# A change to a kernel

A Trainium2 kernel in raw Bass. Each change is traced through the code before it is run; then its result is given, and at the end why.

## The inputs

From the reference program:

~~~python
kernel_name = 'mk_vit_tower_d2_tok_img768_r4_accd10'
~~~

The reference program's inputs, by name, type and shape:

~~~text
x: float32 [4, 3, 224, 224]
L0_tok_conv_w: float32 [192, 3, 4, 4]
L0_tok_conv_b: float32 [192]
L0_tok_k_w: float32 [96, 192]
L0_tok_k_b: float32 [96]
L0_tok_v_w: float32 [96, 192]
L0_tok_v_b: float32 [96]
L0_tok_q_w: float32 [96, 192]
L0_tok_q_b: float32 [96]
L0_tok_proj_w: float32 [192, 96]
L0_tok_proj_b: float32 [192]
L0_attn_Wq: float32 [192, 64]
L0_attn_Wk: float32 [192, 64]
L0_attn_Wv: float32 [192, 192]
L0_attn_Wf: float32 [192, 64]
L0_attn_bf: float32 [64]
L0_attn_Wo: float32 [192, 192]
L0_attn_gamma: float32 [192]
L0_attn_beta: float32 [192]
L0_ffn_w1: float32 [192, 96]
L0_ffn_b1: float32 [96]
L0_ffn_w2: float32 [96, 8]
L0_ffn_b2: float32 [8]
L0_ffn_down_w: float32 [8, 192, 256]
L0_ffn_down_b: float32 [8, 256]
L0_ffn_up_w: float32 [8, 256, 192]
L0_ffn_gamma: float32 [192]
L0_ffn_beta: float32 [192]
L1_attn_w_qkv: float32 [576, 192]
L1_attn_w_proj: float32 [192, 192]
L1_attn_b_proj: float32 [192]
L1_ffn_w_in: float32 [1024, 192]
L1_ffn_g_in: float32 [192]
L1_ffn_w_out: float32 [192, 512]
L1_ffn_g_out: float32 [512]
~~~

## The kernel

This version passes the check below. Parts that the changes do not touch are left out, as marked.

~~~python
from contextlib import ExitStack
import concourse.bass as bass
from concourse import mybir
F32 = mybir.dt.float32
F32R = mybir.dt.float32r
BF16 = mybir.dt.bfloat16
U32 = mybir.dt.uint32
I32 = mybir.dt.int32
ACT = mybir.ActivationFunctionType
ALU = mybir.AluOpType
AX = mybir.AxisListType
B = 4
TOK = 3136
D = 192
KC = 96
T = 112
TPI = TOK // T
NT = B * TPI
CH = 448
TPC = CH // T
CPI = TOK // CH
NC = B * CPI
X1 = 49
LO = 64
# ... lines 25 to 39 left out
HID = 256
# ... lines 41 to 44 left out
    def sb(name, shape, dt=F32):
        return ctx.enter_context(nc.sbuf_tensor(name, shape, dt))
# ... lines 47 to 54 left out
def mixer_phase(nc, ins, h, bns, eye, held):
    with ExitStack() as ctx:
        sb, ps, sem = allocator(nc, ctx, held)
# ... lines 58 to 67 left out
        xq = sb("xq", [X1, TOK])
# ... lines 69 to 87 left out
        w_in = sem("w_in")
# ... lines 89 to 99 left out
        y_out = sem("y_out")
# ... lines 101 to 122 left out
        def _(sp):
# ... lines 124 to 127 left out
            sp.dma_start(projb[:], ins["projb"]).then_inc(w_in, 16)
            sp.dma_start(e48[:], ins["e48"]).then_inc(w_in, 16)
            sp.dma_start(eye[:], ins["eye"]).then_inc(w_in, 16)
            sp.dma_start(xq[:, 0:CH], ins["xT"][0][:, 0:CH]).then_inc(xq_first, 16)
            for b in range(B):
# ... lines 133 to 136 left out
                sp.dma_start(x32[0:X1, 0:KEYS_A], ins["xT"][b][:, 0:KEYS_A]).then_inc(x_in, 16)
                sp.dma_start(x32[LO:XS, 0:KEYS_B], ins["xT"][b][:, KEYS_A:TOK]).then_inc(x_in, 16)
# ... lines 139 to 144 left out
                sp.dma_start(xq[:, first:TOK], ins["xT"][b][:, first:TOK]).then_inc(xq_in, 16)
        @block.gpsimd
        def _(pool):
# ... lines 148 to 161 left out
            for g in range(NC):
                pool.wait_ge(y_out, g + 1)
# ... lines 164 to 172 left out
        def _(act):
            def slots(g):
# ... lines 175 to 189 left out
                nc.scalar.copy(oT[:], pout[:, 0:CH]).then_inc(o_out, 1)
            act.wait_ge(x_in, 32)
            nc.scalar.copy(xh[0][:], x32[:]).then_inc(x_split, 1)
# ... lines 193 to 197 left out
        def _(pe):
            pe.wait_ge(w_in, 16 * 7)
# ... lines 200 to 213 left out
            def first_scores(g, b, u, depth=1):
                q, half, block = units[u]
                rows = slice(half * LO, half * LO + X1)
# ... lines 217 to 238 left out
            def slot_scores(g, b, j, half, passes=(0, 0, 0), run=lambda half: half):
# ... lines 240 to 244 left out
                for n, (x, y) in enumerate(((xh, yh), (xl, yh), (xh, yl))):
# ... lines 246 to 251 left out
                    for i in (1 - half, half) if j < SLOTS - 1 else (0,):
                        rows = slice(i * LO, i * LO + X1)
# ... lines 254 to 278 left out
            def chunk(g, b, nxt, after, first=False):
# ... lines 280 to 292 left out
                for j in range(SLOTS):
# ... lines 294 to 308 left out
                    if j == SHIFT_SLOT and nxt is not None:
                        if after is not None:
                            pe.wait_ge(y_out, g + 3)
# ... lines 312 to 325 left out
            pe.wait_ge(y_out, 2)
# ... lines 327 to 340 left out
        def _(dve):
            dve.wait_ge(w_in, 16 * 7)
# ... lines 343 to 355 left out
            def take_y(g):
# ... lines 357 to 359 left out
                nc.vector.tensor_copy(ynext[:], pmisc[0:XS, 0:CH]).then_inc(y_out, 1)
# ... lines 361 to 436 left out
def finish_stats(nc, name, bns, mean, rstd, vtok, eps, held=(), own=None):
    with ExitStack() as ctx:
        sb, ps, sem = allocator(nc, ctx, own)
# ... lines 440 to 442 left out
        done = sem(f"stats_{name}")
# ... lines 444 to 457 left out
        def _(dve):
            nc.vector.tensor_tensor(mean[:], bns[:, :, 1], bns[:, :, 4], ALU.add).then_inc(done, 1)
            nc.vector.tensor_tensor(dif[:], bns[:, :, 1], bns[:, :, 4], ALU.subtract).then_inc(done, 1)
            nc.vector.tensor_tensor(var[:], bns[:, :, 2], bns[:, :, 5], ALU.add).then_inc(done, 1)
            dve.wait_ge(done, 3)
            nc.vector.tensor_scalar(mean[:], mean[:], 0.5, None, ALU.mult).then_inc(done, 1)
            nc.vector.scalar_tensor_tensor(dif[:], dif[:], D / 4, dif[:], ALU.mult, ALU.mult).then_inc(done, 1)
            dve.wait_ge(done, 5)
            nc.vector.tensor_tensor(var[:], var[:], dif[:], ALU.add).then_inc(done, 1)
            dve.wait_ge(done, 6)
            nc.vector.tensor_scalar(vtok[:], var[:], 1.0 / D, None, ALU.mult).then_inc(done, 1)
            dve.wait_ge(done, 7)
            nc.vector.tensor_scalar(var[:], vtok[:], eps, None, ALU.add).then_inc(ready, 1)
            count = [7]
            def link(ins):
                count[0] = count[0] + 1
                ins.then_inc(done, 1)
                dve.wait_ge(done, count[0])
# ... lines 476 to 478 left out
def attend_route_phase(nc, ins, h, bns, mean, rstd, minus, eye, held, gate, slot, shift, tile_e, tile_r, down,
# ... lines 480 to 484 left out
    with ExitStack() as ctx:
        sb, ps, sem = allocator(nc, ctx, held)
# ... lines 487 to 527 left out
        before = sb("before_in3", [T, T])
# ... lines 529 to 542 left out
        which = sb("which3", [T, TPC, E], U32)
# ... lines 544 to 561 left out
        pqk = ps("pqk2", [128, 512])
# ... lines 563 to 573 left out
        S = {n: sem(f"{n}_2") for n in names}
# ... lines 575 to 584 left out
        def _(sp):
            sp.dma_start(wx[:], ins["wx"]).then_inc(S["wx_in"], 16)
            for dst, name in ((bff, "bff"), (gam, "gam2"),
                              (bet, "bet2"), (sgn, "sgn"), (mask, "mask")):
                sp.dma_start(dst[:], ins[name]).then_inc(S["w_in"], 16)
            sp.dma_start(wo[:], ins["wo2"]).then_inc(S["w_in"], 16)
            for dst, name in ((w1[:], "w1"), (b1[:], "b1"), (w2[:], "w2"), (before[:], "before"),
                              (number[:], "number"), (region[:], "region"), (steps[:], "steps")):
                sp.dma_start(dst, ins[name]).then_inc(R["w_in"], 16)
# ... lines 594 to 663 left out
        def _(pe):
            pe.wait_ge(S["w_in"], 16 * 6)
# ... lines 666 to 683 left out
            def project(g):
# ... lines 685 to 687 left out
                for dst, cols, done in ((pff, slice(128, 256), "ff_mm"), (pqk, slice(0, 128), "qk_mm")):
# ... lines 689 to 692 left out
                    mm.then_inc(S[done], 1)
# ... lines 694 to 715 left out
            def attend(g, tiles):
# ... lines 717 to 723 left out
                elif g:
                    pe.wait_ge(S["h_out"], g)
# ... lines 726 to 795 left out
            pe.wait_ge(R["w_in"], 16 * NR)
# ... lines 797 to 829 left out
        def _(act):
            nc.scalar.preload_act_table_set("natural_log_exp_and_others")
            act.wait_ge(S["minus_out"], 1)
            def normalise(g, tiles):
                if 0 in tiles and g >= 2:
                    act.wait_ge(S["xtr_mm"], g - 1)
                for q in tiles:
                    t = g * TPC + q
                    ac = nc.scalar.activation(xn[g % 2][:, q, 0:D], h[:, t, :], ACT.Identity, bias=minus[:, t:t + 1],
                                              scale=rstd[:, t:t + 1])
                if TPC - 1 in tiles:
                    ac.then_inc(S["xn_half"], 1)
                    act.wait_ge(S["xn_half"], g + 1)
                    nc.scalar.copy(xn[g % 2][:, :, D:256], xn[g % 2][:, :, 128:D]).then_inc(S["xn_ready"], 1)
            def normalise_route(r, tiles):
# ... lines 845 to 849 left out
                for q in tiles:
                    t = r * TPC + q
                    ac = nc.scalar.activation(x[:, q, 0:D], h[:, t, :], ACT.Identity, bias=minus[:, t:t + 1],
                                              scale=rstd[:, t:t + 1])
                if TPC - 1 in tiles:
                    ac.then_inc(R["half_out"], 1)
                    act.wait_ge(R["half_out"], r + 1)
                    nc.scalar.copy(x[:, :, D:256], x[:, :, 128:D]).then_inc(R["xr_ready"], 1)
            def take_r(r):
                act.wait_ge(R["rtr_mm"], r + 1)
                nc.scalar.copy(xrT[:, :, :], ptr[0:KC, :, 0:CH]).then_inc(R["rT_out"], 1)
            def take_hidden(r):
                nc.scalar.preload_act_table(ACT.Gelu)
                act.wait_ge(R["r1_mm"], r + 1)
                nc.scalar.activation(r1[0:KC], prt, ACT.Gelu, bias=b1[:]).then_inc(R["r1_out"], 1)
# ... lines 865 to 868 left out
            def take_n(g):
                act.wait_ge(S["ntr_mm"], g + 1)
                nc.scalar.copy(nT[:, :, :], ptr[0:KC, :, 0:CH]).then_inc(S["nT_out"], 1)
            def gate(g):
                act.wait_ge(S["gate_in"], g + 1)
                nc.scalar.activation(gates[:], gates[:], ACT.Exp, scale=-1.0).then_inc(S["gate_out"], 1)
# ... lines 875 to 883 left out
            def decay(g):
                act.wait_ge(S["cum_out"], g + 1)
                nc.scalar.activation(dec[:], cum[:], ACT.Exp, scale=sgn[:]).then_inc(S["dec_out"], 1)
# ... lines 887 to 891 left out
            def high_x(g):
                act.wait_ge(S["xtr_mm"], g + 1)
                nc.scalar.copy(xh[:, :, :], ptr[:, :, 0:CH]).then_inc(S["xH_out"], 1)
            def states(g, tiles):
                for q in tiles:
                    act.wait_ge(S["st_mm"], g * TPC + q + 1)
                    nc.scalar.copy(snap[:, (q + 1) % TPC, :], pst[:, 0:V1]).then_inc(S["snap_out"], 1)
            def high(half):
                act.wait_ge(down_in[half], 16)
                nc.scalar.copy(down[:, :, half, :], down[:, :, 2 + half, :].bitcast(F32)).then_inc(R["high"], 1)
            normalise(0, range(TPC))
            act.wait_ge(S["wx_in"], 16)
            nc.scalar.copy(wxh[:], wx[:]).then_inc(S["wx_high"], 1)
# ... lines 905 to 953 left out
        def _(dve):
            nc.vector.scalar_tensor_tensor(minus[:], mean[:], -1.0, rstd[:], ALU.mult, ALU.mult).then_inc(
                S["minus_out"], 1)
            dve.wait_ge(S["w_in"], 16 * 6)
# ... lines 958 to 1002 left out
            def elu_in(g):
                dve.wait_ge(S["qk_mm"], g + 1)
                nc.vector.tensor_scalar(elu[:], pqk[:, 0:CH], 0.0, None, ALU.min).then_inc(S["elu_in"], 1)
# ... lines 1006 to 1013 left out
            def elu_out(g):
                dve.wait_ge(S["elu_out"], g + 1)
                nc.vector.scalar_tensor_tensor(elu[:], pqk[:, 0:CH], 0.0, elu[:], ALU.max, ALU.add).then_inc(S["dvec"], 1)
# ... lines 1017 to 1025 left out
            def add_out(g, r):
# ... lines 1027 to 1033 left out
                tt.then_inc(S["h_out" if r else "h_half"], 1)
            def take_stats(g):
                dve.wait_ge(S["h_out"], g + 1)
# ... lines 1037 to 1090 left out
            def split_low(half):
                rows = slice(0, 64 if half == 1 else 128)
# ... lines 1093 to 1128 left out
            dve.wait_ge(R["w_in"], 16 * NR)
# ... lines 1130 to 1177 left out
        sb, ps, sem = allocator(nc, ctx)
# ... lines 1179 to 1195 left out
def tile_phase(nc, ins, eye, down, slot, place, shift, tile_e, tile_r, rows_in, rows_out, held):
    with ExitStack() as ctx:
        sb, ps, sem = allocator(nc, ctx)
# ... lines 1199 to 1213 left out
        py = [ps(f"py3_{i}", [T, 2, 512]) for i in range(2)]
        names = ("w_in", "xtr_mm", "xT_out", "xL_out", "down_mm", "z_out", "zl_out", "up_mm", "y_out", "dvec", "high", "split")
        S = {n: sem(f"{n}_3b") for n in names}
# ... lines 1217 to 1232 left out
        def _(sp):
            sp.dma_start(downb[:], ins["downb"]).then_inc(S["w_in"], 16)
            def rows(ap, t):
                r0 = sp.value_load(tile_r[0:1, bass.ds(t, 1)], min_val=0, max_val=ROWS - CH)
                return ap[bass.ds(r0, CH)].rearrange("(p q) d -> p (q d)", p=T)
            def load(t, i):
                src = rows(rows_in, t)
                if after(t, 2):
                    sp.wait_ge(S["w_in"], 16)
                    sp.wait_ge(S["xtr_mm"], t - 1)
                sp.dma_start(xb[i][:].rearrange("p q d -> p (q d)"), src).then_inc(x_in[i], 16)
            def load_down(t, i):
                e = sp.value_load(tile_e[0:1, bass.ds(t, 1)], min_val=0, max_val=E - 1)
                src = down[:].bitcast(F32)[:, bass.ds(e, 1)].rearrange("p e w d -> p (e w d)")
                if after(t, 2):
                    sp.wait_ge(S["w_in"], 16)
# ... lines 1249 to 1267 left out
        def _(pe):
# ... lines 1269 to 1290 left out
            def up(t, i):
# ... lines 1292 to 1295 left out
                if not isinstance(t, int) or t >= 2:
                    pe.wait_ge(S["y_out"], 2 * t - 2)
                for q in range(TPC):
# ... lines 1299 to 1304 left out
                    if q % 2 == 1:
                        mm.then_inc(S["up_mm"], 1)
# ... lines 1307 to 1316 left out
        def _(act):
            nc.scalar.preload_act_table(ACT.Gelu)
            act.wait_ge(S["w_in"], 16)
            def take_x(t, i):
# ... lines 1321 to 1323 left out
                nc.scalar.copy(xth[i][:, :, :], ptr[:, :, 0:CH]).then_inc(S["xT_out"], 1)
            def gelu(t, i):
                e = act.value_load(tile_e[0:1, bass.ds(t, 1)], min_val=0, max_val=E - 1)
                for m in range(2):
                    bias = downb[:, bass.ds(2 * e + m, 1)]
                    act.wait_ge(S["w_in"], 16)
# ... lines 1330 to 1334 left out
            def store(t, i):
                act.wait_ge(S["w_in"], 16)
                act.wait_ge(S["y_out"], 2 * t + 2)
# ... lines 1338 to 1366 left out
        def _(dve):
            def take_low(t, i):
                dve.wait_ge(S["xT_out"], t + 1)
# ... lines 1370 to 1372 left out
            def take_y(t, i, n):
                if not isinstance(t, int) or t >= 2:
                    dve.wait_ge(y_store[i], 16 * n)
                for pair in range(2):
                    dve.wait_ge(S["up_mm"], 2 * t + pair + 1)
                    nc.vector.tensor_copy(yb[i][:, 2 * pair:2 * pair + 2, :].rearrange("p q d -> p (q d)"),
                                          py[i][:, pair, 0:2 * D]).then_inc(S["y_out"], 1)
# ... lines 1380 to 1410 left out
def attention_and_ffn_phase(nc, ins, h, bns, mean, rstd, var, minus, eye, gate, place, rows_out, out):
    HID = 512
    MAGIC = 12582912.0
    HEAD = 16 * TPC
    RB = D - 128
    LATE = CPI + 2
    RING = LATE + 1
    COLS = (slice(0, 128), slice(128, D))
    ROWS4 = (128, RB)
    with ExitStack() as ctx:
        sb, ps, sem = allocator(nc, ctx)
# ... lines 1422 to 1426 left out
        rows = sb("rows3", [128, 4 * TPC * D])
# ... lines 1428 to 1446 left out
        wqp = sb("wqp4", [128, 4 * D])
# ... lines 1448 to 1452 left out
        xTA = sb("xTA4", [128, RING, CH])
# ... lines 1454 to 1462 left out
        scale = sb("scale4", [128, 2])
# ... lines 1464 to 1467 left out
        kvT = [sb(f"kvT4_{i}", [r, r]) for i, r in enumerate(ROWS4)]
        wimg = sb("wimg4", [128, 2, D])
        ptr = ps("ptr4", [128, 2, 512])
# ... lines 1471 to 1478 stand in the diff
        gout = sb("gout5", [T, HID])
        ones = sb("ones5", [128, 128])
        eyeb = sb("eyeb5", [128, 128], BF16)
        wsum = sb("wsum5", [128, 4])
        wsc = sb("wsc5", [128, 4])
        mhalf5 = sb("mhalf5", [T, NT])
        fac = sb("fac5", [T, NT])
        dif = rstd
        xg = sb("xg5", [T, TPC, D])
        xr = rows[0:T, 4 * TPC * HID // 4:4 * TPC * HID // 4 + TPC * D].rearrange("p (q d) -> p q d", q=TPC)
        xq = gambet[:, :, :].rearrange("p c d -> p (c d)").bitcast(BF16).rearrange("p (q d) -> p q d", q=TPC)
        xT = sb("xT5", [KC, 2, CH], BF16)
# ... lines 1491 to 1497 stand in the diff
        yg5 = flat[:, 0:TPC * HID].rearrange("p (q n) -> p q n", q=TPC)
        ho = flat[:, TPC * HID:TPC * HID + TPC * D].rearrange("p (q d) -> p q d", q=TPC)
        yr = xn2[:, :, :, :].rearrange("p i q d -> p (i q d)").rearrange("p (q n) -> p q n", q=TPC)
        yq = wT2[0:T, 0:TPC * HID // 2].bitcast(BF16).rearrange("p (q n) -> p q n", q=TPC)
# ... lines 1502 to 1505 left out
        r2 = sb("r2_5", [T, TPC])
        s2 = sb("s2_5", [T, TPC])
# ... lines 1508 to 1515 stand in the diff
                 "off4_out", "xn_ready", "xtr_mm", "xH_out", "xL_out", "xT_out", "qk_mm", "b_sum", "a_sum",
                 "g_mm", "g_out", "gt_mm", "gt_out", "t2_mm", "t2_out", "kv_mm", "kv_out", "m1_mm", "m1_out",
                 "wi_mm", "wi_out", "o_mm", "h_out", "dvec", "split")
        S = {n: sem(f"{n}_4") for n in names}
        names5 = ("w_in", "gin_in", "set", "wc", "wsum_mm", "wsc_out", "ready", "xq_out", "xtr_mm", "xT_out", "in_mm", "up_mm",
                  "sg_out", "y_out", "yg_out", "ssq_out", "r2_in", "r2_out", "yq_out", "ytr_mm", "yT_out", "o_mm",
                  "o_out", "stored", "dvec", "dvec2", "xg_out", "am_out", "fac_in", "fac_out", "scaled", "d2_out",
                  "xr_out", "yr_out", "s2_out", "ya_out")
        F = {n: sem(f"{n}_5") for n in names5}
        out_t = out.rearrange("b (t p) d -> p (b t) d", p=T)
        gathered = [sem(f"gathered{i}_4") for i in range(2)]
# ... lines 1527 to 1533 stand in the diff
        def _(sp):
            sp.dma_start(gam, ins["gam3"]).then_inc(S["e_in"], 16)
            sp.dma_start(bet, ins["bet3"]).then_inc(S["e_in"], 16)
# ... lines 1537 to 1547 stand in the diff
            for g in range(NC):
                store(g)
            sp.wait_ge(F["stored"], 16 * NC)
        @block.gpsimd
        def _(pool):
# ... lines 1553 to 1560 left out
            def gather_rows(g, tiles):
                if 0 in tiles and g >= 2:
                    pool.wait_ge(S["acc_out"], g - 1)
# ... lines 1564 to 1583 left out
            for s in range(-LEAD, NC):
# ... lines 1585 to 1587 left out
                    factor(s + 3)
                if here(s + 4):
                    gather_rows(s + 4, (3,))
# ... lines 1591 to 1597 stand in the diff
                    if g:
                        pool.wait_ge(F[("ya_out", "yr_out")[pair]], g)
                    pool.wait_ge(F["y_out"], g * TPC + q + 1)
# ... lines 1601 to 1604 left out
            factor5(0, slice(0, HEAD))
            pool.wait_ge(F["gin_in"], 32)
            for g in range(NC):
# ... lines 1608 to 1615 stand in the diff
            pe.wait_ge(S["w_ready"], 4)
            def transposes(g):
                pe.wait_ge(S["xn_ready"], g + 1)
                if g:
                    pe.wait_ge(S["xT_out"], g)
# ... lines 1621 to 1635 left out
            def q_and_k(g, b, c):
                for m in range(3):
# ... lines 1638 to 1641 left out
                    elif m == 1 and g:
                        pe.wait_ge(S["b_sum"], g)
                        if b and c <= 2:
                            pe.wait_ge(S[("t2_out", "m1_out", "wi_out")[c]], b)
# ... lines 1646 to 1650 left out
                    for n, (w, x) in enumerate(steps):
                        mm = pe.matmul(pqk[m % 2][:, 0:CH], w, x, start=(n == 0), stop=(n == 4))
                    mm.then_inc(S["qk_mm"], 1)
            def map_half(n, r, bank):
                if n % CPI == 0 and r == 0:
                    pe.wait_ge(S["wi_out"], n // CPI + 1)
                for i in range(2):
                    ts = slice((2 * r + i) * T, (2 * r + i + 1) * T)
                    dst = po[0:T, bank, i * D:(i + 1) * D]
                    pe.matmul(dst, xTA[:, n % RING, ts], wimg[:, 0, :], start=True, stop=False,
                              skip_group_check=True)
                    mm = pe.matmul(dst, xTB[:, n % RING, ts], wimg[0:RB + 1, 1, :], start=False, stop=True,
                                   skip_group_check=True)
                mm.then_inc(S["o_mm"], 1)
# ... lines 1665 to 1671 stand in the diff
                pe.wait_ge(S["h_out"], 2 * n + r + 2)
                map_half(n, r, 0)
            def turn_gram(b):
                pe.wait_ge(S["g_out"], b + 1)
                pe.wait_ge(S["b_sum"], CPI * (b + 1))
                pe.transpose(pqk[1][:, 0:128], gsb[:, 0, D - 128:D], eye[:]).then_inc(S["gt_mm"], 1)
            def two(i, cols):
                return pqk[1][0:ROWS4[i], i * D:i * D + cols]
            def keys_map(b):
                pe.wait_ge(S["gt_out"], b + 1)
                for i in range(2):
                    for c, k in enumerate(ROWS4):
                        mm = pe.matmul(two(i, D), gsb[0:k, c, COLS[i]], wT[0:k, c, D:2 * D],
                                       start=(c == 0), stop=(c == 1), skip_group_check=True)
                mm.then_inc(S["t2_mm"], 1)
            def values_map(b):
                pe.wait_ge(S["t2_out"], b + 1)
                if b + 1 < B:
                    pe.wait_ge(S["b_sum"], CPI * (b + 1) + 1)
                for i in range(2):
                    for c, k in enumerate(ROWS4):
                        v = slice(2 * D + COLS[i].start, 2 * D + COLS[i].stop)
                        mm = pe.matmul(two(i, ROWS4[i]), wT[0:k, c, v], t2[0:k, c, COLS[i]],
                                       start=(c == 0), stop=(c == 1), skip_group_check=True)
                mm.then_inc(S["kv_mm"], 1)
            def project_map(b):
                pe.wait_ge(S["kv_out"], b + 1)
                for i, k in enumerate(ROWS4):
                    mm = pe.matmul(two(i, D), kvT[i][:], wpT[0:k, i, :], start=True, stop=True, skip_group_check=True)
                mm.then_inc(S["m1_mm"], 1)
            def image_map(b):
                pe.wait_ge(S["m1_out"], b + 1)
                if b + 1 < B:
                    pe.wait_ge(S["b_sum"], CPI * (b + 1) + 2)
                for i in range(2):
                    for c, k in enumerate(ROWS4):
                        mm = pe.matmul(two(i, D), wq[0:k, c, COLS[i]], m1[0:k, c, :],
                                       start=(c == 0), stop=(c == 1), skip_group_check=True)
                mm.then_inc(S["wi_mm"], 1)
# ... lines 1711 to 1741 stand in the diff
                        for q in range(TPC):
                            mm = pe.transpose(pyt[:, half, k * CH + q * T:k * CH + (q + 1) * T],
                                              yq[:, q, (2 * half + k) * 128:(2 * half + k + 1) * 128], eyeb[0:T, 0:T])
                    mm.then_inc(F["ytr_mm"], 1)
            def enter(g):
                pe.wait_ge(F["xT_out"], g + 1)
                if g == 0:
                    pe.wait_ge(F["ready"], 3)
# ... lines 1750 to 1758 stand in the diff
                pe.wait_ge(F["yT_out"], 2 * g + 2)
                for i in range(2):
                    q = 2 * pair + i
                    for k in range(4):
# ... lines 1763 to 1768 stand in the diff
                    values_map(b - 1)
                if b and c == 2:
                    image_map(b - 1)
# ... lines 1772 to 1775 left out
                if b and c == 0:
                    keys_map(b - 1)
                if b and c == 1:
                    project_map(b - 1)
                if s >= LATE:
                    map_out(s - LATE)
# ... lines 1782 to 1817 stand in the diff
        @block.scalar
        def _(act):
            nc.scalar.preload_act_table(ACT.Silu)
            def rows_entered(g):
                for q in range(TPC):
                    t = g * TPC + q
                    ac = nc.scalar.activation(acc[g % 3][:, q, :], h[:, t, :], ACT.Identity, bias=minus[:, t:t + 1],
                                              scale=rstd[:, t:t + 1])
                ac.then_inc(S["xa_out"], 1)
            def rows_normed(g):
# ... lines 1828 to 1830 left out
                for q in range(TPC):
                    ac = nc.scalar.activation(yf[:, q, :], acc[g % 3][:, q, :], ACT.Identity, bias=off[:, q:q + 1],
                                              scale=rst[:, q:q + 1])
# ... lines 1834 to 1844 left out
            def high(g):
                act.wait_ge(S["xtr_mm"], g + 1)
                nc.scalar.copy(xh[:, :, :], ptr[:, :, 0:CH]).then_inc(S["xH_out"], 1)
            def copies(g):
# ... lines 1849 to 1852 left out
                nc.scalar.copy(xTB[0:RB, g % RING, :], ptr[0:RB, 1, 0:CH]).then_inc(S["xT_out"], 1)
# ... lines 1854 to 1859 left out
            for s in range(-LEAD, NC):
# ... lines 1861 to 1872 left out
                if s >= 0:
                    magnitudes(s, c, 2)
                    if c == CPI - 1:
                        act.wait_ge(S["g_mm"], CPI * (b + 1))
                        if b:
                            act.wait_ge(S["t2_mm"], b)
                        nc.scalar.copy(gsb[:, 0, :], pg[0][:, 0:D])
# ... lines 1880 to 1889 stand in the diff
                    act.wait_ge(F["ssq_out"], g * TPC + q)
                if q == 0 and g:
                    act.wait_ge(F["r2_in"], g)
                act.wait_ge(F["y_out"], g * TPC + q + 1)
                nc.scalar.activation(junk5, y[:, q, :], ACT.Square, accum_out=ssq[:, q:q + 1]).then_inc(
                    F["ssq_out"], 1)
            def scaled_y(g):
                act.wait_ge(F["s2_out"], g + 1)
                for q in (0, 1):
                    ac = nc.scalar.activation(yr[:, q, :], yg5[:, q, :], ACT.Copy, bias=MAGIC, scale=s2[:, q:q + 1])
# ... lines 1900 to 1904 left out
            def take_y(g):
                for half in range(2):
                    act.wait_ge(F["ytr_mm"], 2 * g + half + 1)
                    nc.scalar.copy(yT[:, 2 * half:2 * half + 2, :],
                                   pyt[:, half, 0:2 * CH].rearrange("p (k c) -> p k c", k=2)).then_inc(F["yT_out"], 1)
# ... lines 1910 to 1933 left out
        def _(dve):
            def add_experts(g):
# ... lines 1936 to 1945 left out
                st.then_inc(S["acc_out"], 1)
                dve.wait_ge(S["acc_out"], g + 1)
# ... lines 1948 to 1987 left out
            def add_half(n, r, bank):
                p = 2 * n + r
                if p:
                    dve.wait_ge(S["h_out"], p + 2)
                dve.wait_ge(S["o_mm"], p + 1)
                two = h[:, 2 * p:2 * p + 2, :]
                nc.vector.tensor_tensor(two, two, po[0:T, bank, 0:2 * D].rearrange("p (q d) -> p q d", q=2),
                                        ALU.add).then_inc(S["h_out"], 1)
                if p:
                    stats_of(2 * p - 2)
# ... lines 1998 to 2007 left out
            def gram_turned(b):
                dve.wait_ge(S["gt_mm"], b + 1)
                nc.vector.tensor_copy(gsb[0:RB, 1, 0:128], pqk[1][128 - RB:128, 0:128]).then_inc(S["gt_out"], 1)
                dve.wait_ge(S["a_sum"], 2 * CPI * (b + 1))
                dve.wait_ge(S["b_sum"], CPI * (b + 1))
# ... lines 2013 to 2018 left out
            def keys_mapped(b):
                dve.wait_ge(S["t2_mm"], b + 1)
                for i, r in enumerate(ROWS4):
                    cp = nc.vector.tensor_copy(t2[0:r, i, :], two(i, D))
                cp.then_inc(S["t2_out"], 1)
            def values_mapped(b):
                dve.wait_ge(S["kv_mm"], b + 1)
                for i, r in enumerate(ROWS4):
                    tt = nc.vector.tensor_tensor(kvT[i][:], two(i, r), heads[0:r, 0:r], ALU.mult)
                tt.then_inc(S["kv_out"], 1)
            def map_projected(b):
                dve.wait_ge(S["m1_mm"], b + 1)
                for i, r in enumerate(ROWS4):
                    ts = nc.vector.tensor_scalar(m1[0:r, i, :], two(i, D), scale[0:r, i:i + 1], None, ALU.mult)
                ts.then_inc(S["m1_out"], 1)
            def image_mapped(b):
                dve.wait_ge(S["wi_mm"], b + 1)
                for i, r in enumerate(ROWS4):
                    cp = nc.vector.tensor_copy(wimg[0:r, i, :], two(i, D))
                cp.then_inc(S["wi_out"], 1)
            def split_weights():
                for dst, src in ((slice(0, D), slice(0, D)), (slice(D, 256), slice(D + 128, 2 * D)),
                                 (slice(256, 2 * D), slice(D, D + 128))):
                    nc.vector.tensor_copy(wh[:, :, dst], wT[:, :, src]).then_inc(S["split"], 1)
# ... lines 2043 to 2054 left out
            def sum_weights():
                dve.wait_ge(F["w_in"], 32)
                link5(nc.vector.memset(wsum[:], 0.0))
                nc.vector.tensor_reduce(wsum[0:KC, 0:1], win, AX.XY, ALU.add, apply_absolute_value=True)
                nc.vector.tensor_reduce(wsum[:, 1:2], wout, AX.XY, ALU.add,
                                        apply_absolute_value=True).then_inc(F["wc"], 1)
                nc.vector.tensor_copy(eyeb[:], eye[:]).then_inc(F["ready"], 1)
                dve.wait_ge(F["wsum_mm"], 1)
                nc.vector.tensor_scalar(wsc[:, 0:1], po[:, 0, 448:449], 1.0 / (2 * HID * D), 1e-5, ALU.mult, ALU.max)
                nc.vector.tensor_scalar(wsc[:, 1:2], po[:, 1, 448:449], 1.0 / (HID * D), 1e-5, ALU.mult,
                                        ALU.max).then_inc(F["wsc_out"], 1)
            def round_weights():
                dve.wait_ge(F["wsc_out"], 1)
                link5(nc.vector.reciprocal(wsc[:, 2:4], wsc[:, 0:2]))
                link5(nc.vector.tensor_scalar(win, win, wsc[0:KC, 2:3], MAGIC, ALU.mult, ALU.add))
                link5(nc.vector.tensor_scalar(win, win, MAGIC, 1.0, ALU.subtract, ALU.min))
                nc.vector.tensor_scalar(winq[:], win, -1.0, None, ALU.max).then_inc(F["ready"], 1)
                link5(nc.vector.tensor_scalar(wout, wout, wsc[:, 3:4], MAGIC, ALU.mult, ALU.add))
                link5(nc.vector.tensor_scalar(wout, wout, MAGIC, 1.0, ALU.subtract, ALU.min))
                nc.vector.tensor_scalar(woutq[:], wout, -1.0, None, ALU.max).then_inc(F["ready"], 1)
                dve.wait_ge(F["ready"], 3)
            def finish(n, cols):
                nc.vector.tensor_tensor(mean[:, cols], bns[:, cols, 1], bns[:, cols, 4], ALU.add)
                nc.vector.tensor_tensor(dif[:, cols], bns[:, cols, 1], bns[:, cols, 4], ALU.subtract)
                link5(nc.vector.tensor_tensor(var[:, cols], bns[:, cols, 2], bns[:, cols, 5], ALU.add))
                nc.vector.tensor_scalar(mean[:, cols], mean[:, cols], 0.5, None, ALU.mult)
                link5(nc.vector.scalar_tensor_tensor(dif[:, cols], dif[:, cols], D / 4, dif[:, cols], ALU.mult,
                                                     ALU.mult))
                link5(nc.vector.tensor_tensor(var[:, cols], var[:, cols], dif[:, cols], ALU.add))
                nc.vector.tensor_scalar(var[:, cols], var[:, cols], (1 + 1e-6) / D, 1e-11, ALU.mult,
                                        ALU.add).then_inc(F["fac_in"], 1)
                dve.wait_ge(F["fac_in"], n + 1)
            def weigh_in(g):
                for q in range(TPC):
                    t = g * TPC + q
                    ins_ = nc.vector.scalar_tensor_tensor(xg[:, q, :], h[:, t, :], mean[:, t:t + 1], gin[:],
                                                          ALU.subtract, ALU.mult)
                ins_.then_inc(F["xg_out"], 1)
            def largest_in(g):
                dve.wait_ge(F["xg_out"], g + 1)
                nc.vector.tensor_reduce(am[:], xg[:], AX.X, ALU.max, apply_absolute_value=True).then_inc(F["am_out"], 1)
            scales = [0]
            def scaling(ins):
                scales[0] = scales[0] + 1
# ... lines 2099 to 2105 stand in the diff
                nc.vector.tensor_scalar(dx[g % 2][:], am[:], wsc[0:T, 0:1], None, ALU.mult)
                scaling(nc.vector.reciprocal(sx[:], am[:]))
                scaling(nc.vector.tensor_tensor(sx[:], sx[:], fac[:, g * TPC:(g + 1) * TPC], ALU.mult))
                for q in range(TPC):
                    ins_ = nc.vector.tensor_scalar(xr[:, q, :], xg[:, q, :], sx[:, q:q + 1], MAGIC, ALU.mult, ALU.add)
                ins_.then_inc(F["xr_out"], 1)
                dve.wait_ge(F["xr_out"], g + 1)
                if g:
                    dve.wait_ge(F["xtr_mm"], g)
                nc.vector.tensor_scalar(xq, xr, MAGIC, None, ALU.subtract).then_inc(F["xq_out"], 1)
            def gated(g, q):
                if g:
                    dve.wait_ge(F["yg_out"], (g - 1) * TPC + q + 1)
# ... lines 2119 to 2125 stand in the diff
                nc.vector.tensor_scalar(ms2[:], ssq[:], 1.0 / HID, 1e-6, ALU.mult, ALU.add).then_inc(F["r2_in"], 1)
            def largest_y(g, pair):
                dve.wait_ge(F["yg_out"], g * TPC + 2 * pair + 2)
                nc.vector.tensor_reduce(am2[:, 2 * pair:2 * pair + 2], yg5[:, 2 * pair:2 * pair + 2, :], AX.X, ALU.max,
                                        apply_absolute_value=True)
# ... lines 2131 to 2135 left out
            def quant_y(g):
                dve.wait_ge(F["r2_out"], g + 1)
                dve.wait_ge(F["r2_in"], g + 1)
                if g:
                    dve.wait_ge(F["ya_out"], g)
                link2(nc.vector.tensor_copy(s2[:], r2[:]))
                link2(nc.vector.tensor_tensor(am2[:], am2[:], r2[:], ALU.mult))
                if g:
                    dve.wait_ge(F["o_out"], 2 * g)
                link2(nc.vector.tensor_scalar(am2[:], am2[:], 1e-5, 1.0 / 127, ALU.max, ALU.mult))
                link2(nc.vector.reciprocal(s2[:], am2[:]))
                nc.vector.tensor_scalar(d2[:], am2[:], wsc[0:T, 1:2], None, ALU.mult).then_inc(F["d2_out"], 1)
                nc.vector.tensor_tensor(s2[:], s2[:], r2[:], ALU.mult).then_inc(F["s2_out"], 1)
                dve.wait_ge(F["s2_out"], g + 1)
                if g:
                    dve.wait_ge(F["yq_out"], 2 * g)
                for q in (2, 3):
                    ins_ = nc.vector.tensor_scalar(yr[:, q, :], yg5[:, q, :], s2[:, q:q + 1], MAGIC, ALU.mult, ALU.add)
                ins_.then_inc(F["yr_out"], 1)
            def result(g, pair):
                if pair == 0 and g:
                    dve.wait_ge(F["stored"], 16 * g)
                dve.wait_ge(F["d2_out"], g + 1)
                dve.wait_ge(F["o_mm"], 2 * g + pair + 1)
                for i in range(2):
                    q = 2 * pair + i
                    st = nc.vector.scalar_tensor_tensor(ho[:, q, :], po[0:T, 1, i * D:(i + 1) * D], d2[:, q:q + 1],
                                                        h[:, g * TPC + q, :], ALU.mult, ALU.add)
                st.then_inc(F["o_out"], 1)
# ... lines 2165 to 2170 stand in the diff
                if s >= CPI and c == 1:
                    values_mapped(b - 1)
                if s >= CPI and c == 2:
                    image_mapped(b - 1)
# ... lines 2175 to 2182 left out
                if s >= CPI and c == 0:
                    keys_mapped(b - 1)
                if s >= CPI and c == 1:
                    map_projected(b - 1)
                if here(s + 2):
                    add_moe(s + 2)
                if s >= LATE:
                    add_out(s - LATE)
                if here(s + 2):
                    offset4(s + 2)
                if s >= 0:
                    dve.wait_ge(S["qk_mm"], 3 * s + 2)
# ... lines 2195 to 2221 stand in the diff
                    weigh_in(g + 2)
                gated(g, 0)
                gated(g, 1)
                if g + 2 < NC:
                    largest_in(g + 2)
# ... lines 2227 to 2245 stand in the diff
            result(NC - 1, 0)
            result(NC - 1, 1)
def vit_tower(nc, ins, out):
    with ExitStack() as ctx:
        sb, ps, sem = allocator(nc, ctx)
        h = sb("h", [T, NT, D])
        bns = sb("bns", [T, NT, 6])
        eye = sb("eye", [128, 128])
        mean = sb("mean", [T, NT])
        rstd = sb("rstd", [T, NT])
        var = sb("var", [T, NT])
        minus = sb("minus", [T, NT])
# ... lines 2258 to 2330 left out
    arrays, ins = {}, {}
# ... lines 2332 to 2334 left out
        ins[name] = nc.dram_tensor(f"in_{name}", a.shape, mybir.dt.from_np(a.dtype), kind="ExternalInput").ap()
# ... lines 2336 to 2339 left out
~~~

## The check

Each version is built for the chip and then run in the instruction-level simulator with its race detector on. The run must end, and the outputs must be finite and agree with the reference within bounds. A version can fail by a data race, a semaphore race, a deadlock, NaN or inf, wrong values, a read of memory that it has not written, or a refusal by the build. The simulator fills memory that was never written with NaN and refuses most reads of bytes that still belong to an earlier tile.

## Change 1, to the kernel above

~~~diff
--- before.py
+++ after.py
@@ -1471,8 +1471,9 @@
         pqk = [ps(f"pqk4_{i}", [128, 512]) for i in range(2)]
         pg = [ps(f"pg4_{i}", [128, 512]) for i in range(2)]
         po = ps("po4", [128, 2, 512])
-        win = rows[0:KC, 0:4 * HID].rearrange("p (c n) -> p c n", c=2)
-        wout = rows[:, 4 * HID:4 * HID + 4 * D].rearrange("p (k n) -> p k n", k=4)
+        ring = xTA[:, :, :].rearrange("p i n -> p (i n)")
+        win = ring[0:KC, 2 * CH:2 * CH + 4 * HID].rearrange("p (c n) -> p c n", c=2)
+        wout = ring[:, 2 * CH + 4 * HID:2 * CH + 4 * HID + 4 * D].rearrange("p (k n) -> p k n", k=4)
         winq = sb("winq5", [KC, 2, 2 * HID], BF16)
         woutq = sb("woutq5", [128, 4, D], BF16)
         gin = sb("gin5", [T, D])
@@ -1491,7 +1492,7 @@
         am = sb("am5", [T, TPC])
         sx = sb("sx5", [T, TPC])
         dx = [sb(f"dx5_{i}", [T, TPC]) for i in range(2)]
-        sg = [sb("sg5_0", [T, HID]), wqp[0:T, 0:HID]]
+        sg = [sb("sg5_0", [T, HID])[:, :], wqp[0:T, 0:HID]]
         junk5 = spent[0:T, :]
         y = rows[0:T, 0:TPC * HID].rearrange("p (q n) -> p q n", q=TPC)
         flat = sums3[:, :, :, :].rearrange("p i q d -> p (i q d)")
@@ -1508,8 +1509,11 @@
         d2 = sb("d2_5", [T, TPC])
         ptrb = ptr[:, :, :].rearrange("p i n -> p (i n)").bitcast(BF16).rearrange("p (i n) -> p i n", i=2)
         pyt = ptrb
-        pxt = ptrb[0:KC, 0, 0:2 * CH].rearrange("p (c n) -> p c n", c=2)
-        pga = pqk
+        pob = po[:, :, :].rearrange("p i n -> p (i n)").bitcast(BF16).rearrange("p (i n) -> p i n", i=2)
+        def pxt(g):
+            return (ptrb if g <= APART else pob)[0:KC, 0, 0:2 * CH].rearrange("p (c n) -> p c n", c=2)
+        def pga(g, q):
+            return pqk[q % 2 if g else 0]
         pup = pg
         names = ("e_in", "w_in", "w_ready", "xa_out", "half_out", "acc_out", "stat_out", "agg_out", "veps_out",
                  "rst_out", "off_out", "nrm_out", "dvec3", "hm_out", "stat4_out", "agg4_out", "veps4_out", "rst4_out",
@@ -1527,7 +1531,8 @@
         block = ctx.enter_context(nc.Block())
         NW = 5
         LEAD = 4
-        AFTER = CPI
+        AFTER = CPI + 1
+        APART = CPI + 1
         def here(g):
             return 0 <= g < NC
         @block.sync
@@ -1537,11 +1542,10 @@
             for dst, name in ((wT, "wT4"), (wq, "wq4"), (wpT, "wpT4"), (heads[:], "heads"),
                               (wimg[RB:RB + 1, 1, :], "bproj4")):
                 sp.dma_start(dst, ins[name]).then_inc(S["w_in"], 16)
+            sp.dma_start(win, ins["win5"]).then_inc(F["w_in"], 16)
+            sp.dma_start(wout, ins["wout5"]).then_inc(F["w_in"], 16)
             sp.dma_start(gin[:], ins["gin5"]).then_inc(F["gin_in"], 16)
             sp.dma_start(gout[:], ins["gout5"]).then_inc(F["gin_in"], 16)
-            sp.wait_ge(S["acc_out"], NC)
-            sp.dma_start(win, ins["win5"]).then_inc(F["w_in"], 16)
-            sp.dma_start(wout, ins["wout5"]).then_inc(F["w_in"], 16)
             def store(g):
                 sp.wait_ge(F["o_out"], 2 * g + 2)
                 sp.dma_start(out_t[:, g * TPC:(g + 1) * TPC, :], ho).then_inc(F["stored"], 16)
@@ -1591,7 +1595,7 @@
                 if here(s + 2):
                     factor4(s + 2)
             def factor5(n, cols):
-                pool.wait_ge(F["fac_in"], n + 1)
+                pool.wait_ge(F["fac_in"], min(n + 1, 2))
                 nc.gpsimd.tensor_tensor(fac[:, cols], var[:, cols], mhalf5[:, cols], ALU.pow).then_inc(F["fac_out"], 1)
             def weigh(g, pair):
                 for q in (2 * pair, 2 * pair + 1):
@@ -1608,8 +1612,9 @@
                 weigh(g, 0)
                 weigh(g, 1)
                 root_of(g)
-                if g == AFTER:
-                    factor5(1, slice(HEAD, NT))
+                if g in (AFTER, AFTER + 1):
+                    half = HEAD + (g - AFTER) * (NT - HEAD) // 2
+                    factor5(1 + g - AFTER, slice(half, half + (NT - HEAD) // 2))
         @block.tensor
         def _(pe):
             pe.wait_ge(S["w_in"], 16 * NW)
@@ -1665,7 +1670,7 @@
             def map_out(n):
                 for r in range(2):
                     pe.wait_ge(S["h_out"], 2 * n + r + 1)
-                    if n == NC - 2 - LATE:
+                    if n == 0:
                         pe.wait_ge(F["wsc_out"], 1)
                     map_half(n, r, r)
             def map_late(n, r):
@@ -1711,31 +1716,39 @@
             def weights_summed():
                 pe.wait_ge(F["set"], 2)
                 pe.wait_ge(F["wc"], 1)
-                pe.wait_ge(S["h_out"], 2 * (NC - 2 - LATE) + 2)
                 pe.matmul(po[:, 0, 448:449], ones[:], wsum[:, 0:1], start=True, stop=True, skip_group_check=True)
                 pe.matmul(po[:, 1, 448:449], ones[:], wsum[:, 1:2], start=True, stop=True,
                           skip_group_check=True).then_inc(F["wsum_mm"], 1)
             def transpose_in(g):
-                if g:
-                    pe.wait_ge(F["yT_out"], 2 * g - 2)
-                else:
+                if g == 0:
                     pe.wait_ge(S["xT_out"], NC)
                     pe.wait_ge(S["xL_out"], NC)
+                elif g <= APART:
+                    pe.wait_ge(F["xT_out"], g)
+                    pe.wait_ge(F["yT_out"], max(2 * g - 3, 0))
+                else:
+                    pe.wait_ge(F["xT_out"], g)
+                    pe.wait_ge(S["h_out"], 2 * NC + 2)
                 pe.wait_ge(F["xq_out"], g + 1)
                 for q in range(TPC):
                     for c in range(2):
-                        mm = pe.transpose(pxt[:, c, q * T:(q + 1) * T], xq[:, q, c * KC:(c + 1) * KC], eyeb[0:T, 0:T])
+                        mm = pe.transpose(pxt(g)[:, c, q * T:(q + 1) * T], xq[:, q, c * KC:(c + 1) * KC], eyeb[0:T, 0:T])
                 mm.then_inc(F["xtr_mm"], 1)
             def into(g, q):
                 if g * TPC + q >= 2:
                     pe.wait_ge(F["y_out"], g * TPC + q - 1)
-                for dst, o, done in ((pga, HID, "in_mm"), (pup, 0, "up_mm")):
+                if 1 <= g * TPC + q <= TPC:
+                    pe.wait_ge(F["sg_out"], g * TPC + q)
+                if g == 1 and q == 1:
+                    pe.wait_ge(S["wi_out"], B)
+                for dst, o, done in ((pga(g, q), HID, "in_mm"), (pup[q % 2], 0, "up_mm")):
                     for c in range(2):
-                        mm = pe.matmul(dst[q % 2][0:T], xT[:, c, q * T:(q + 1) * T], winq[:, c, o:o + HID],
+                        mm = pe.matmul(dst[0:T], xT[:, c, q * T:(q + 1) * T], winq[:, c, o:o + HID],
                                        start=(c == 0), stop=(c == 1))
                     mm.then_inc(F[done], 1)
             def transpose_y(g):
-                pe.wait_ge(F["xT_out"], min(g + 2, NC))
+                if g < APART:
+                    pe.wait_ge(F["xT_out"], g + 2)
                 pe.wait_ge(F["yq_out"], 2 * g + 2)
                 for half in range(2):
                     for k in range(2):
@@ -1750,9 +1763,6 @@
                     pe.wait_ge(S["a_sum"], 2 * NC)
                     pe.wait_ge(S["g_out"], B)
                 into(g, 0)
-                if g == 0:
-                    pe.wait_ge(S["wi_out"], B)
-                into(g, 1)
             def outof(g, pair):
                 if 2 * g + pair:
                     pe.wait_ge(F["o_out"], 2 * g + pair)
@@ -1763,6 +1773,7 @@
                         mm = pe.matmul(po[0:T, 1, i * D:(i + 1) * D], yT[:, k, q * T:(q + 1) * T], woutq[:, k, :],
                                        start=(k == 0), stop=(k == 3), skip_group_check=True)
                 mm.then_inc(F["o_mm"], 1)
+            weights_summed()
             for s in range(NC):
                 b, c = divmod(s, CPI)
                 if b and c == 1:
@@ -1782,36 +1793,44 @@
                 if s == 0:
                     pe.wait_ge(S["split"], 4)
                 q_and_k(s, b, c)
-                if s == NC - 3:
-                    weights_summed()
             turn_gram(B - 1)
             transpose_in(0)
             map_late(NC - LATE, 0)
+            keys_map(B - 1)
             map_late(NC - LATE, 1)
-            keys_map(B - 1)
+            enter(0)
+            values_map(B - 1)
             map_late(NC - LATE + 1, 0)
-            values_map(B - 1)
+            into(0, 1)
             project_map(B - 1)
             map_late(NC - LATE + 1, 1)
+            into(0, 2)
             image_map(B - 1)
-            enter(0)
-            for g in range(NC):
-                if g:
-                    transpose_y(g - 1)
-                into(g, 2)
-                if g + 1 < NC:
-                    transpose_in(g + 1)
+            transpose_in(1)
+            into(0, 3)
+            enter(1)
+            into(1, 1)
+            for g in range(1, NC):
+                late = NC - CPI + g - 1
+                transpose_y(g - 1)
+                if late < NC:
+                    into(g, 2)
+                    if g + 1 < NC:
+                        transpose_in(g + 1)
+                else:
+                    if g + 1 < NC:
+                        transpose_in(g + 1)
+                    into(g, 2)
                 into(g, 3)
-                if g < CPI:
-                    map_late(NC - CPI + g, 0)
-                if g:
-                    outof(g - 1, 0)
-                if g < CPI:
-                    map_late(NC - CPI + g, 1)
-                if g:
-                    outof(g - 1, 1)
+                if late < NC:
+                    map_late(late, 0)
+                outof(g - 1, 0)
+                if late < NC:
+                    map_late(late, 1)
+                outof(g - 1, 1)
                 if g + 1 < NC:
                     enter(g + 1)
+                    into(g + 1, 1)
             transpose_y(NC - 1)
             outof(NC - 1, 0)
             outof(NC - 1, 1)
@@ -1880,10 +1899,12 @@
                         nc.scalar.copy(gsb[0:RB, 1, 128:D], pg[1][0:RB, 0:RB]).then_inc(S["g_out"], 1)
             def take_x(g):
                 act.wait_ge(F["xtr_mm"], g + 1)
-                nc.scalar.copy(xT[:, :, :], pxt).then_inc(F["xT_out"], 1)
+                nc.scalar.copy(xT[:, :, :], pxt(g)).then_inc(F["xT_out"], 1)
             def silu(g, q):
                 act.wait_ge(F["in_mm"], g * TPC + q + 1)
-                nc.scalar.activation(sg[q % 2][:], pga[q % 2][0:T], ACT.Silu, scale=dx[g % 2][:, q:q + 1]).then_inc(
+                if 1 <= g * TPC + q <= TPC:
+                    act.wait_ge(F["y_out"], g * TPC + q)
+                nc.scalar.activation(sg[q % 2 if g else 0], pga(g, q)[0:T], ACT.Silu, scale=dx[g % 2][:, q:q + 1]).then_inc(
                     F["sg_out"], 1)
             def squares(g, q):
                 if g * TPC + q:
@@ -2099,7 +2120,7 @@
                 ins.then_inc(F["scaled"], 1)
                 dve.wait_ge(F["scaled"], scales[0])
             def quant_in(g):
-                dve.wait_ge(F["fac_out"], 1 if (g + 1) * TPC <= HEAD else 2)
+                dve.wait_ge(F["fac_out"], 1 if (g + 1) * TPC <= HEAD else 3)
                 dve.wait_ge(F["am_out"], g + 1)
                 scaling(nc.vector.tensor_tensor(am[:], am[:], fac[:, g * TPC:(g + 1) * TPC], ALU.mult))
                 scaling(nc.vector.tensor_scalar(am[:], am[:], 1e-5, 1.0 / 127, ALU.max, ALU.mult))
@@ -2119,7 +2140,7 @@
                     dve.wait_ge(F["ssq_out"], (g - 1) * TPC + q + 1)
                 dve.wait_ge(F["up_mm"], g * TPC + q + 1)
                 dve.wait_ge(F["sg_out"], g * TPC + q + 1)
-                nc.vector.scalar_tensor_tensor(y[:, q, :], pup[q % 2][0:T], dx[g % 2][:, q:q + 1], sg[q % 2][:],
+                nc.vector.scalar_tensor_tensor(y[:, q, :], pup[q % 2][0:T], dx[g % 2][:, q:q + 1], sg[q % 2 if g else 0],
                                                ALU.mult, ALU.mult).then_inc(F["y_out"], 1)
             def mean_square(g):
                 dve.wait_ge(F["ssq_out"], (g + 1) * TPC)
@@ -2165,6 +2186,8 @@
             dve.sem_inc(S["h_out"], 2)
             dve.wait_ge(S["w_in"], 16 * NW)
             split_weights()
+            sum_weights()
+            round_weights()
             dve.wait_ge(S["e_in"], 32)
             for s in range(-3, NC):
                 b, c = divmod(s, CPI)
@@ -2195,27 +2218,38 @@
                     nc.vector.tensor_reduce(sums[b % 2][:, 1, c:c + 1], pqk[1][:, 0:CH], AX.X, ALU.add,
                                             apply_absolute_value=True).then_inc(S["b_sum"], 1)
                 if s == NC - 3:
-                    sum_weights()
+                    dve.wait_ge(S["b_sum"], s + 1)
+                    finish(0, slice(0, HEAD))
                 if s == NC - 2:
-                    finish(0, slice(0, HEAD))
-                    round_weights()
-                if s == NC - 1:
                     dve.wait_ge(F["gin_in"], 32)
                     weigh_in(0)
                     largest_in(0)
+                if s == NC - 1:
                     quant_in(0)
+                    weigh_in(1)
+                    largest_in(1)
             gram_turned(B - 1)
             add_half(NC - LATE, 0, 0)
+            keys_mapped(B - 1)
             add_half(NC - LATE, 1, 0)
-            keys_mapped(B - 1)
+            gated(0, 0)
+            values_mapped(B - 1)
             add_half(NC - LATE + 1, 0, 0)
-            values_mapped(B - 1)
+            gated(0, 1)
             map_projected(B - 1)
             add_half(NC - LATE + 1, 1, 0)
+            quant_in(1)
+            gated(0, 2)
+            largest_y(0, 0)
             image_mapped(B - 1)
-            weigh_in(1)
-            largest_in(1)
-            for g in range(NC):
+            weigh_in(2)
+            gated(0, 3)
+            largest_in(2)
+            mean_square(0)
+            largest_y(0, 1)
+            quant_y(0)
+            for g in range(1, NC):
+                late = NC - CPI + g - 1
                 if g + 1 < NC:
                     quant_in(g + 1)
                 if g + 2 < NC:
@@ -2227,19 +2261,17 @@
                 gated(g, 2)
                 largest_y(g, 0)
                 gated(g, 3)
-                if g < CPI:
-                    add_half(NC - CPI + g, 0, 0)
-                if g == CPI:
+                if late < NC:
+                    add_half(late, 0, 0)
+                if late == NC:
                     dve.wait_ge(S["h_out"], 2 * NC + 2)
                     stats_of(NT - 2)
-                if g:
-                    result(g - 1, 0)
+                result(g - 1, 0)
                 mean_square(g)
                 largest_y(g, 1)
-                if g < CPI:
-                    add_half(NC - CPI + g, 1, 0)
-                if g:
-                    result(g - 1, 1)
+                if late < NC:
+                    add_half(late, 1, 0)
+                result(g - 1, 1)
                 quant_y(g)
                 if g == AFTER:
                     finish(1, slice(HEAD, NT))
~~~

### Trace

1. The hunks in order.
- `win`, `wout` move from `rows` to `ring`, a flat view of `xTA` [128, 10, 448]. `sg[0]` becomes an AP.
- `pxt(g)` picks ptr bank 0 or po bank 0. `pga(g, q)` picks pqk[0] for g = 0, else pqk[q % 2].
- `AFTER = APART = 8`. The weight DMAs lose their `acc_out` wait.
- `factor5` waits for at most 2, and its second part splits over g = 8 and 9.
- The po guard moves to n == 0, and `weights_summed` to the start.
- The PE tail is reordered.
- `take_x` and `silu` follow the new buffers. `quant_in` waits for `fac_out` 3.
- DVE runs the weight work before its loop, and its tail is reordered.

2. Does the ring view fit? CH = 448 and HID = 512. `win` covers 896..2944 and `wout` 2944..3712 of 4480 floats, so ring slots 2 to 8. The writer is the DMA, and `dve.wait_ge(F["w_in"], 32)` precedes the first read. Could ACT's `copies(2)` overwrite them? It needs `xtr_mm`, and so `xn_ready`, whose rows come from `add_experts` in the DVE loop. That loop starts after `round_weights`, which ends at `dve.wait_ge(F["ready"], 3)`. After that only `winq` and `woutq` are used. The exact `xn_ready` chain is left out.

3. Can startup deadlock? PE waits for `set` 2 and `wc` 1, then multiplies into po. DVE reaches `wc` needing only w_in and its own counts, then waits for `wsum_mm`. The writers of `set` and `w_ready` are left out, but nothing printed places them after the DVE weight work. po is next written by `map_out(0)` at s = 9, behind `wsc_out` 1, which follows both DVE reads.

4. `finish(0)` at s = 25. `add_out(16)` gives p = 32 and 33, whose `stats_of(62)` and `stats_of(64)` cover tiles up to 63. HEAD = 64 needs exactly 0..63. The lost semaphore separation is restored by `dve.wait_ge(S["b_sum"], s + 1)` = 26, whose reduce is queued after those stats on the strict FIFO. It overwrites rstd columns 0..63; ACT's `rows_entered` for chunks up to 15 was consumed long before. `weigh_in(0)` comes at s = 26, after `fac_in`.

5. s = 27: `quant_in(0)` reads xg and then `weigh_in(1)` rewrites it. `quant_in` waits for `xr_out` 1 after its last xg and sx read, so xg, am and sx are free. `xr` lies in rows 2048..2816, with the gathers of chunk 27 consumed earlier. `y` in rows 0..2048 no longer collides with the weights.

6. The PE and DVE tails by hand.
- h_out starts at 2, so after chunk 18 it is 40. `map_late(19, 0)` wants 40. DVE does add_half(19,0), keys_mapped, add_half(19,1), giving 42.
- PE does keys_map, map_late(19,1), `enter(0)`, values_map, map_late(20,0) which wants 42, into(0,1).
- DVE does gated(0,0), values_mapped, add_half(20,0), gated(0,1). PE project_map needs kv_out, map_late(20,1) wants 43, and both are met.
- into(0,2) wants y_out 1 and sg_out 2; `silu(0,1)` wants y_out 1. All precede.
- DVE then does map_projected, add_half(20,1), quant_in(1), gated(0,2). quant_in(1) wants xtr_mm 1, met.
- PE image_map and transpose_in(1) want m1_out 4 and xq_out 2. into(0,3) wants y_out 2 and sg_out 3. No cycle shows.
- wimg is replaced by `image_mapped(3)` after add_half(20,1) has waited for o_mm 42. Chunk 21 waits for wi_out 4.

7. Are the banks of g = 0 safe? The four gates share pqk[0] and sg[0]. PE's `sg_out` wait for indices 1..4 frees pqk[0]; ACT's `y_out` wait for the same indices frees sg[0]. Index 5 takes pqk[1] and sg[1] = wqp, after `pe.wait_ge(S["wi_out"], B)`. Index 6 returns to bank 0 and sg[0] with y_out 5, index 7 to bank 1 with y_out 6. For pup, y_out index−1 frees the bank used two before. The maps run on pqk[1], so the map chain does not meet the gates on pqk[0].

8. Is early phase-5 data laid over live map weights? `yq` lies on wT2 and `yr` on xn2, but both start after `s2_out` 1, behind image_mapped(3). `junk5` lies on `spent`, whose definition is left out, and squares(0,0) may now run before image_map(3). The printed lines show no map reading `spent`.

9. ptr sharing. transpose_in(g) for g ≤ 8 waits for `yT_out` 2g−3: at g = 2 that is 1, the half-0 copy of take_y(0). pxt is only in bank 0, so half 1 may still be read. transpose_y(g) for g < 8 waits for xT_out g+2, which frees pxt(g+1). Its WAR against take_y(g−1) is closed by `outof(g-1)`, which waited for yT_out 2g.

10. po bank 0 from g = 9: `pob[..., 0, 0:896]` is 1792 bytes of bank 0. transpose_in(9) waits for h_out 58 = 2 + 56, the last add_half, issued by DVE at g = 7. `xT_out` g covers the earlier pxt read. outof stays in bank 1, so its start flags clear nothing here. In PE's g = 8 trip transpose_in(9) precedes into(8,2); quant_in(9) heads DVE's g = 8 trip and needs none of into(8,2). No cycle.

11. Is xT overwritten early? take_x(g+1) must follow into(g,3), which still comes after transpose_in(g+1) as before. The only printed wait in take_x is `xtr_mm`, so the guard must be in ACT's loop order, left out and unchanged. The relation on PE between transpose_in(g+1) and into(g,3) did not change.

12. Late chunks: late = 20 + g gives 21..27 for g = 1..7 on both engines, and late == 28 at g = 8, where the last stats run just before `finish(1)`. Pool's parts are 64..88 and 88..112, both after fac_in 2. quant_in(16), in trip 15, waits for fac_out 3; weigh_in(16) is in trip 14. root_of(8) precedes Pool's fac_in wait, so quant_y(8) can proceed.

13. dx[0] is rewritten by quant_in(2) after gated(0,3), which itself waited for all four sg_out. The APs `sg[...]` and `pga(g, q)[0:T]` are legal SBUF and PSUM operands. SBUF does not grow.

14. No fault appears in the printed lines. The riskiest new access is the shared pqk[0]/sg[0] during image 3's map chain, closed by the paired `sg_out` and `y_out` waits. The remaining doubt is the hidden ACT loop order, `spent`, and the writers of `set` and `w_ready`. The forecast is a pass.

Verdict before the run: it passes the check (chance of passing: 79 in 100).

### Result

The version passed the check. It also gave the right result on a Trainium2 chip.

## Why change 1 passed

A near version failed with a data race:

~~~text
RaceCondition: Single-core race (core 0)
READ(wimg4) without proper synchronization with prior op WRITE(wimg4) which is DVE instruction #4314, but this READ is only synchronized with DVE instructions through #4311.
Prior Instruction I-23245 : DVE TensorCopy wait:S[wi_mm_4]>=4 out=[dt.float32@wimg4_set:[[384, 128], [1, 192]]] in=[dt.float32@pqk4_1_set:[[512, 128], [1, 192]]] 
Current Instruction I-17733 :  PE Matmult wait:S[h_out_4]>=43 out=[dt.float32@po4_set:[[1024, 112], [1, 192]]] in=[dt.float32@wimg4_set:[[384, 128], [1, 192]], dt.float32@xTA4_set+224:[[4480, 128], [1, 112]]] start_tensor_calc=True stop_tensor_calc=False tile_size=(128, 128) tile_position=(0, 0) 
~~~

From that version to this one:

~~~diff
--- before.py
+++ after.py
@@ -1798,13 +1798,13 @@
             map_late(NC - LATE, 0)
             keys_map(B - 1)
+            map_late(NC - LATE, 1)
             enter(0)
-            map_late(NC - LATE, 1)
             values_map(B - 1)
+            map_late(NC - LATE + 1, 0)
             into(0, 1)
             project_map(B - 1)
-            map_late(NC - LATE + 1, 0)
+            map_late(NC - LATE + 1, 1)
+            into(0, 2)
             image_map(B - 1)
-            into(0, 2)
-            map_late(NC - LATE + 1, 1)
             transpose_in(1)
             into(0, 3)
@@ -2232,15 +2232,15 @@
             add_half(NC - LATE, 0, 0)
             keys_mapped(B - 1)
+            add_half(NC - LATE, 1, 0)
             gated(0, 0)
-            add_half(NC - LATE, 1, 0)
             values_mapped(B - 1)
+            add_half(NC - LATE + 1, 0, 0)
             gated(0, 1)
             map_projected(B - 1)
+            add_half(NC - LATE + 1, 1, 0)
             quant_in(1)
-            add_half(NC - LATE + 1, 0, 0)
-            image_mapped(B - 1)
             gated(0, 2)
             largest_y(0, 0)
-            add_half(NC - LATE + 1, 1, 0)
+            image_mapped(B - 1)
             weigh_in(2)
             gated(0, 3)
~~~

The place most easily broken is `wimg`, which has one copy. Chunks 19 and 20 still need image 2's map while PE and DVE build image 3's in the same tail. `image_mapped(B - 1)` overwrites it.

In this version PE runs `map_late(NC - LATE + 1, 1)` before `image_map(B - 1)`. DVE runs `add_half(NC - LATE + 1, 1, 0)` before `image_mapped(B - 1)`. For chunk 20, half 1, p = 41, so `dve.wait_ge(S["o_mm"], p + 1)` waits for 42, the last matmul reading the old map. Chunk 21 is held by `pe.wait_ge(S["wi_out"], n // CPI + 1)`, that is 4.

The near version had `image_map(B - 1)` and `into(0, 2)` before that `map_late`, and `image_mapped(B - 1)` between the two `add_half` calls of chunk 20. Its PE Matmult waited only for `h_out_4` >= 43, reached by `add_half(NC - LATE + 1, 0, 0)`. DVE could then copy `pqk4_1` into `wimg4` on `wi_mm_4` >= 4 with nothing ordering it against the read. The message names this pair. The message gives the DVE write as the prior operation, so half 1 of chunk 20 could even take image 3's map. The rule comes from the code and the message: a single buffer that another engine reads may, with no barrier between, be replaced only after a wait that covers its last reader.

The trace in hindsight. The forecast was right. Step 6 decided it: it recounts `h_out` 40, 42 and 43 correctly and closes the overwrite of `wimg` with `o_mm` 42.

Step 4 is false in "whose `stats_of(62)` and `stats_of(64)` cover tiles up to 63": each half updates two tiles, so those calls reach tile 65. `finish(0)` needs 0..63, so the conclusion stands.

Step 14 ranks shared pqk[0]/sg[0] as riskiest; the near run points to `wimg`.

Steps 2, 3, 8 and 11 rested partly on left-out lines: the `xn_ready` chain, the writers of `set` and `w_ready`, the definition of `spent`, and ACT's loop order. The pass settles these for the simulator, and the chip result was also right.

To carry over. When a tail that builds the next map is interleaved with matmuls still using the old one, find the last reader of the single buffer. Check on both queues that the overwrite comes after a completion wait covering that reader.
